# A change to a kernel

A Trainium2 kernel in raw Bass. Each change is traced through the code before it is run; then its result is given, and at the end why.

## The inputs

The reference program's inputs, by name, type and shape:

~~~text
L0_attn_x: float32 [2, 1024, 128]
L0_attn_Wq: float32 [6, 128, 128]
L0_attn_bq: float32 [6, 128]
L0_attn_Wk: float32 [6, 128, 128]
L0_attn_bk: float32 [6, 128]
L0_attn_Wv: float32 [6, 128, 128]
L0_attn_bv: float32 [6, 128]
L0_attn_Wo: float32 [6, 128, 128]
L0_attn_bo: float32 [6, 128]
L0_attn_W1: float32 [6, 128, 512]
L0_attn_b1: float32 [6, 512]
L0_attn_W2: float32 [6, 512, 128]
L0_attn_b2: float32 [6, 128]
L0_attn_ln1_g: float32 [6, 128]
L0_attn_ln1_b: float32 [6, 128]
L0_attn_ln2_g: float32 [6, 128]
L0_attn_ln2_b: float32 [6, 128]
L0_attn_lnf_g: float32 [128]
L0_attn_lnf_b: float32 [128]
L0_ffn_kernel: float32 [128, 128]
L0_ffn_bias: float32 [128]
L0_ffn_a: float32 [128, 16]
L0_ffn_b: float32 [16, 128]
~~~

## The kernel

This version passes the check below. Parts that the changes do not touch are left out, as marked.

~~~python
from contextlib import ExitStack
from itertools import groupby
import concourse.bass as bass
from concourse import mybir
F32 = mybir.dt.float32
F16 = mybir.dt.float16
BF16 = mybir.dt.bfloat16
ALU = mybir.AluOpType
ACT = mybir.ActivationFunctionType
AX_X = mybir.AxisListType.X
P = 128
L, B, T, D, HID, NH = 6, 2, 1024, 128, 512, 16
HD = D // NH
SETS = 4
AHEAD = 8
# ... lines 16 to 19 left out
TB = T // P
HC = HID // P
KROWS = 101
MSCALE = 256.0
SCALE = float(HD) ** -0.5
# ... lines 25 to 27 left out
def plan_chunks():
# ... lines 29 to 31 left out
    plan, at = [], 0
    for f, q0, n in pieces:
        plan.append((at // BANK, at % BANK, f, q0, n))
        at += n
    return plan
PLAN = plan_chunks()
CHUNKS = PLAN[-1][0] + 1
# ... lines 39 to 47 stand in the diff
        runs.append((free, len(list(run))))
    names = "abcdefgh"[:len(runs)]
    v = ap.rearrange(f"p ({' '.join(names)}) -> p {' '.join(names)}",
                     **{k: 1 << n for k, (_, n) in zip(names, runs)})
    return v[(slice(None),) + tuple(slice(None) if free else 0 for free, _ in runs)]
def packed(ap, f, bits):
    runs = [len(list(run)) for free, run in
            groupby([not (f >> i) & 1 for i in range(bits - 1, -1, -1)] + [True] * 5) if free]
    names = "abcdefgh"[:len(runs)]
    return ap.rearrange(f"p ({' '.join(names)}) -> p {' '.join(names)}",
                        **{k: 1 << n for k, n in zip(names, runs)})
# ... lines 59 to 90 stand in the diff
    for s in range(SETS):
        for c in range(CHUNKS):
            i = at((s, c)) + LAG
            if s:
                i = max(i, places[s - 1, CHUNKS - 1] + EVAC + c // 2)
            if places:
                i = max(i, last)
            places[s, c] = last = i
    return places
def value_moves(i):
    j = 2 * (i - END_AT - VALUES_AT)
    return (j, j + 1) if 0 <= j < CHUNKS else ()
def work_uses(cur, tail, nxt):
    uses = [[] for _ in FLOW]
    first = first_passes(cur, tail, nxt)
    if tail:
# ... lines 107 to 109 left out
        for g in range(2):
            uses[at(AT_TURN_1) + g].append(("t1", g))
            uses[at(AT_TURN_2) + g].append(("t2", g))
        for i in range(2 * HC):
            uses[MLP_AT + i].append(("f1", i))
    for u in ([1, 2, 3] if cur else []) + ([0] if nxt else []):
        uses[first[u, CHUNKS - 1] + TURN_LAG].append(("turn", u))
        uses[first[u, CHUNKS - 1] + TURN_LAG + EXTRA_LAG].append(("e", u))
    for g in range(2):
        if cur:
            uses[at(AT_EM) + g].append(("em", g))
            uses[at(AT_MASKED) + g].append(("c", g))
        if nxt:
            uses[at(AT_PROJECT) + g].append(("q", g))
# ... lines 124 to 131 stand in the diff
    return s > 0 and c in POOL_LO
def lo_count(s, c, pool):
    return sum(by_pool(i, j) == pool for i in range(s + 1) for j in range(CHUNKS) if (i, j) <= (s, c))
def work_order(cur, tail, nxt):
    order = []
    for place in work_uses(cur, tail, nxt):
        for kind, i in place:
# ... lines 139 to 143 left out
def build(nc, x, wq, wk, wv, wo, w1, w2, acols, tcols, rows, lnf, fw, fbias, fa, fb,
          ident, masks, kextra, qextra, qrows, pos, nmask, out):
    with ExitStack() as ctx:
        def sb(name, shape, dt=F32):
            return ctx.enter_context(nc.sbuf_tensor(name, shape, dt))
# ... lines 149 to 158 left out
        xn = sb("xn", [P, TB, D])
# ... lines 160 to 162 left out
        csum = sb("csum", [P, T])
# ... lines 164 to 176 left out
        em = sb("em", [P, T])
        num = sb("num", [P, B, T])
        den = sb("den", [P, B, T])
        hid = sb("hid", [P, HC, T])
# ... lines 181 to 186 left out
        rows_sb = sb("rows_sb", [P, 6, D])
        lnf_sb = sb("lnf_sb", [P, 2, D])
        stats = sb("stats", [P, TB, 6])
# ... lines 190 to 195 stand in the diff
        masks_sb = sb("masks_sb", [P, 4 + 32 + 32])
        kext = sb("kext", [P, P], F16)
        nm = sb("nm", [P, T])
# ... lines 199 to 212 left out
        pre = sem("pre")
# ... lines 214 to 218 left out
        attn_w = (sem("attn_w0"), sem("attn_w1"))
        names = ["tail_w", "work_full", "work_free0", "work_free1", "hi_cast", "lo_cast",
                 "q_in0", "q_in1", "q_in2", "q_in3", "k_in0", "k_in1", "k_in2", "k_in3",
# ... lines 222 to 234 stand in the diff
            def __init__(self, cur, tail, nxt):
                self.order = work_order(cur is not None, tail is not None, nxt is not None)
            def bank(self, key):
                return work[:, self.order.index(key) % 2, :]
            def claim(self, eng, key):
                i = self.order.index(key)
                if i >= 2:
                    eng.wait_ge(work_free[i % 2], i // 2)
            def filled(self, eng, key):
                eng.wait_ge(work_full, self.order.index(key) + 1)
            def free(self, key):
                return work_free[self.order.index(key) % 2]
            def freed(self, eng, key):
                i = self.order.index(key)
                eng.wait_ge(work_free[i % 2], i // 2 + 1)
        def phases(eng, run):
            def end(n):
                eng.sem_inc(phase_in, 1)
                eng.wait_ge(phase_out, n)
                eng.sem_inc(phase_begun, 1)
# ... lines 255 to 257 left out
            end(2)
            with eng.Fori(0, L - 1) as l:
                run(1, 0, 0, l + 1)
                end(2 * l + 3)
                run(0, 1, 1, l + 1)
                end(2 * l + 4)
            run(1, 0, None, None)
            end(2 * L + 1)
            run(None, 1, None, None)
            end(2 * L + 2)
        def first_units(cur, nxt):
            return ([1, 2, 3] if cur is not None else []) + ([0] if nxt is not None else [])
# ... lines 270 to 279 stand in the diff
        pre_steps = (["amax", "amax_t", "amax_all", "amax_b", "scale", "q_div", "q_round", "q_clip",
                      "w_int4", "fat_t", "fat", "lora", "weff"])
        for which in ("in", "out"):
            for b in range(B):
                pre_steps += [f"{which}{b}_{s}" for s in ("mv", "rstd", "xn")]
# ... lines 285 to 299 left out
        def after(eng, step):
            eng.wait_ge(pre, NPRE[step])
        def prev(eng, step):
            if NPRE[step] > 1:
                eng.wait_ge(pre, NPRE[step] - 1)
        def value_block(j):
            a, i = divmod(j, 4)
            src = s2[32 * a:32 * a + 32, :, :].rearrange("p g (t s i d) -> p (g t) s i d", t=4, s=SETS, i=4)
            def place(part):
# ... lines 309 to 313 left out
        def _(sp):
            for dst, src in ((fw_sb[:], fw), (fa_sb[:], fa), (fb_sb[0:16, :], fb), (ident_sb[:], ident),
# ... lines 316 to 321 left out
                sp.dma_start(dst, src).then_inc(consts_in, 16)
            sp.dma_start(h[:], x.rearrange("b (t p) d -> p (b t) d", p=P)).then_inc(x_in, 16)
            sp.dma_start(hid[:, 0, :].rearrange("p (t d) -> p t d", t=TB),
                         pos.rearrange("(t p) d -> p t d", p=P)).then_inc(x_in, 16)
            def attn_weights(b, l):
                one = bass.ds(l, 1)
                for i, src in enumerate((wq, wk, wv)):
                    sp.dma_start(qkv_sb[:, b, i, :], src[one, :, :].rearrange("a p n -> (a p) n")).then_inc(attn_w[b], 16)
                sp.dma_start(acols_sb[:, b, :], acols[one, :, :].rearrange("a p n -> (a p) n")).then_inc(attn_w[b], 16)
            def restack(u, b):
                r = slice(32 * u, 32 * u + 32)
                for i, part in enumerate((0, 1, 0)):
                    sp.dma_start(kst[32 * i:32 * i + 32, u % 2, :], k_hl[r, part, :]).then_inc(k_in[u], 16)
                for i, part in enumerate((0, 0, 1)):
                    sp.dma_start(qs[32 * i:32 * i + 32, u, :], q_hl[r, part, :]).then_inc(q_in[u], 16)
            def run(cur, tail, nxt, nl, tl=None):
# ... lines 338 to 343 stand in the diff
                    one = bass.ds(tl, 1)
                    for dst, src in ((tcols_sb[:], tcols), (wo_sb[:], wo), (w1_sb[:], w1)):
                        sp.dma_start(dst, src[one, :, :].rearrange("a p n -> (a p) n")).then_inc(tail_w, 16)
                    sp.dma_start(rows_sb[:].rearrange("p r d -> p (r d)"),
                                 rows[one, :].rearrange("a n -> (a n)").partition_broadcast(P)).then_inc(tail_w, 16)
                    sp.dma_start(w2_sb[:], w2[one, :, :].rearrange("a (c p) n -> p (a c) n", p=P)).then_inc(tail_w, 16)
                if nxt is not None:
                    sp.wait_ge(lo_cast, 4)
                    restack(0, nxt)
                    restack(1, nxt)
            def clear(n):
                sp.wait_ge(phase_in, 4 * n)
                sp.sem_inc(cleared, 1)
                sp.sem_clear(range(S[names[0]].num, S[names[-1]].num + 1))
                sp.sem_inc(phase_out, 1)
# ... lines 359 to 371 left out
            for b in range(B):
                after(sp, f"out{b}_bias")
                sp.dma_start(out[b].rearrange("(t p) d -> p t d", p=P),
                             h[:, b * TB:(b + 1) * TB, :]).then_inc(stored, 16)
            sp.wait_ge(stored, 16 * B)
        @block.tensor
        def _(pe):
# ... lines 379 to 384 left out
            pe.transpose(work[0:1, 0, 0:P], qtmp[:, 0:1], ident_sb[:]).then_inc(pre, 1)
            after(pe, "amax_all")
            pe.matmul(work[:, 0, 0:1], one_row[0:1, :], qtmp[0:1, 1:2], start=True, stop=True).then_inc(pre, 1)
            after(pe, "w_int4")
            pe.transpose(work[0:16, 0, 0:P], fa_sb[:], ident_sb[:]).then_inc(pre, 1)
            after(pe, "fat")
            pe.matmul(work[:, 0, 0:D], fat[0:16, :], fb_sb[0:16, :], start=True, stop=True).then_inc(pre, 1)
            def half_ffn(which, b):
                for g in range(2):
                    prev(pe, f"{which}{b}_t{g}")
                    transposes(b, g, work[:, g, :]).then_inc(pre, 1)
                for g in range(2):
                    prev(pe, f"{which}{b}_f{g}")
                    for i in range(4):
                        mm = pe.matmul(work[:, g, i * P:(i + 1) * P],
                                       ht[:, (b * TB + 4 * g + i) * P:][:, 0:P], weff[:],
                                       start=True, stop=True)
                    mm.then_inc(pre, 1)
            for b in range(B):
                half_ffn("in", b)
                for g in range(2):
                    prev(pe, f"ln{b}_t{g}")
                    transposes(b, g, work[:, g, :]).then_inc(pre, 1)
            def run(cur, tb, nxt, nl):
# ... lines 409 to 415 stand in the diff
                        pe.wait_ge(attn_w[nxt], 64 * nl + 64)
                        if tb is not None:
                            pe.wait_ge(ht_ready, 4)
                    W.claim(pe, (kind, g))
                    pe.matmul(W.bank((kind, g)), qkv_sb[:, nxt, i, :], ht[:, nxt * T + g * BANK:][:, 0:BANK],
                              start=True, stop=True).then_inc(work_full, 1)
                def values():
                    if cur is not None:
                        pe.wait_ge(p_ready, SETS * CHUNKS)
                    for t in range(TB):
                        mm = pe.matmul(s2[:, t // 4, (t % 4) * P:(t % 4 + 1) * P], ht[:, nxt * T + t * P:][:, 0:P],
                                       qkv_sb[:, nxt, 2, :], start=True, stop=True)
                    mm.then_inc(v_ready, 1)
                def scores(u, c, dst, nrows, ready):
                    for at, f, q0, n in in_chunk(c):
                        q = qs[0:nrows, u, :]
                        rhs = q[:, q0:q0 + n] if f == 0 else queries(q, f, 5)
                        o = dst[:, at:at + n] if f == 0 else packed(dst[:, at:at + n], f, 5)
                        mm = pe.matmul(o, ks[0:nrows, u, f, :, :].rearrange("p s j -> p (s j)"), rhs,
# ... lines 435 to 442 stand in the diff
                        pe.wait_ge(s1_free, n - 1)
                    scores(u, c, s1[:, c % 2, :], KROWS, s1_ready)
                def second_pass(u, c):
                    n = u * CHUNKS + c
# ... lines 447 to 451 left out
                def weigh(u, c):
                    n = u * CHUNKS + c
# ... lines 454 to 459 left out
                    for k, weights in enumerate((high, plo[:, n % BUFS, :])):
                        for at, f, q0, cnt in in_chunk(c):
                            pr = weights[:, at:at + cnt]
# ... lines 463 to 470 left out
                                mm = pe.matmul(queries(sums[0:96, g * BANK:(g + 1) * BANK], f & 15, 4), lhs,
                                               packed(part, f & 15, 4), start=False, stop=True,
                                               skip_group_check=True)
# ... lines 474 to 480 stand in the diff
                    mm.then_inc(work_full, 1)
                def extras(u):
                    pe.wait_ge(mx_ready, first.index(u) + 1)
                    W.claim(pe, ("e", u))
                    o = W.bank(("e", u))
                    for t in range(TB):
                        r = slice(96, P) if t < 4 else slice(64, 96)
# ... lines 488 to 515 left out
                def turn(k, g):
                    pe.wait_ge(xn_ready, k)
                    W.claim(pe, (f"t{k}", g))
                    transposes(tb, g, W.bank((f"t{k}", g))).then_inc(work_full, 1)
                def mlp_1(i):
                    g, c = divmod(i, HC)
                    pe.wait_ge(ht_ready, g + 1)
                    W.claim(pe, ("f1", i))
                    pe.matmul(W.bank(("f1", i)), w1_sb[:, c * P:(c + 1) * P],
                              ht[:, tb * T + g * BANK:][:, 0:BANK], start=True, stop=True).then_inc(work_full, 1)
                def mlp_2(t):
                    g, i = divmod(t, 4)
                    pe.wait_ge(hid_ready, HC * (g + 1))
                    if i == 0:
                        W.claim(pe, ("f2", g))
                    for c in range(HC):
                        mm = pe.matmul(W.bank(("f2", g))[:, i * P:(i + 1) * P], hid[:, c, t * P:(t + 1) * P],
# ... lines 533 to 540 stand in the diff
                    for u, c in passes[i]:
                        first_pass(u, c)
                    if cur is not None:
                        for u, c in weigh_at[i]:
                            weigh(u, c)
                    for use, k in uses[i]:
# ... lines 547 to 550 left out
                        if use == "em":
# ... lines 552 to 558 left out
                        if use == "f1":
# ... lines 560 to 564 left out
                        if use == "q":
                            project(0, "q", k)
                        if use == "k":
# ... lines 568 to 576 stand in the diff
                half_ffn("out", b)
        @block.scalar
        def _(act):
            def run(cur, tb, nxt, nl):
                W = Work(cur, tb, nxt)
                first = first_units(cur, nxt)
                lasts = first_passes(cur is not None, tb is not None, nxt is not None)
                e_at = {u: lasts[u, CHUNKS - 1] + TURN_LAG + EXTRA_LAG for u in first}
                def cast_hi(i, kind, dst, g):
                    if i == 0 and g == 0:
                        act.wait_ge(attn_w[nxt], 64 * nl + 64)
                    W.filled(act, (kind, g))
# ... lines 589 to 603 stand in the diff
                    n = u * CHUNKS + c
                    if n >= BUFS:
                        act.wait_ge(pv_done, n - BUFS + 1)
                    act.wait_ge(s2_ready, n + 1)
                    used = sum(x[-1] for x in in_chunk(c))
                    act.activation(probs[:, n % BUFS, 0:used], s2[:, c % 2, 0:used], ACT.Exp,
                                   scale=SCALE).then_inc(p_ready, 1)
                def take_sums(u):
                    act.wait_ge(pv_done, (u + 1) * CHUNKS)
                    r = slice(32 * u, 32 * u + 32)
                    act.copy(num[r, cur, :], sums[32:64, :]).then_inc(pv_evac, 1)
                    act.copy(den[r, cur, :], sums[64:96, :]).then_inc(pv_evac, 1)
                def extras(u):
                    W.filled(act, ("e", u))
                    n = first.index(u)
                    act.copy(qs[96:P, u, 0:BANK], W.bank(("e", u))[96:P, :])
                    act.copy(qs[96:P, u, BANK:T], W.bank(("e", u))[64:96, :]).then_inc(ext_done, 1)
                    act.wait_ge(ext_done, n + 1)
                    act.sem_inc(W.free(("e", u)), 1)
                def turned(k, g):
                    key = (f"t{k}", g)
                    W.filled(act, key)
                    act.activation(ht[:, tb * T + g * BANK:][:, 0:BANK], W.bank(key), ACT.Identity,
                                   bias=tcols_sb[:, 2 * k + 4:2 * k + 5],
# ... lines 628 to 633 stand in the diff
                        act.wait_ge(tail_w, 80)
                    act.activation(num[:, tb, :], num[:, tb, :], ACT.Identity, bias=bv_col,
                                   scale=1.0).then_inc(att_ready, 1)
                def gelu(i):
                    g, c = divmod(i, HC)
                    W.filled(act, ("f1", i))
                    act.activation(hid[:, c, g * BANK:(g + 1) * BANK], W.bank(("f1", i)), ACT.Gelu,
                                   bias=tcols_sb[:, 1 + c:2 + c], scale=1.0).then_inc(hid_ready, 1)
                    act.wait_ge(hid_ready, i + 1)
                    act.sem_inc(W.free(("f1", i)), 1)
                def masked_weights(g):
                    W.filled(act, ("em", g))
                    act.activation(em[:, g * BANK:(g + 1) * BANK], W.bank(("em", g)), ACT.Exp,
                                   scale=SCALE * MSCALE).then_inc(W.free(("em", g)), 1)
                def masked_sums(g):
                    W.filled(act, ("c", g))
                    act.copy(csum[:, g * BANK:(g + 1) * BANK], W.bank(("c", g))).then_inc(W.free(("c", g)), 1)
                def place_values(j):
                    if j == 0:
                        act.wait_ge(v_ready, 1)
                        if cur is not None:
# ... lines 655 to 663 stand in the diff
                    if tb is not None and place[0] == "f1":
                        gelu(place[1])
                    for u, c in passes[i]:
                        copy_scores(u, c)
                    if cur is not None:
                        for u in range(SETS):
                            if i == weigh_places[u, CHUNKS - 1] + 1:
                                take_sums(u)
                        if i - at(AT_EM) in (0, 1):
                            masked_weights(i - at(AT_EM))
                        if i - at(AT_MASKED) in (0, 1):
                            masked_sums(i - at(AT_MASKED))
                    for u in first:
                        if i == e_at[u] + 1:
                            extras(u)
# ... lines 679 to 684 stand in the diff
                            turned(2, i - at(AT_TURN_2))
                    if nxt is not None:
                        if i - at(AT_PROJECT) in (0, 1):
                            cast_hi(0, "q", q_hl, i - at(AT_PROJECT))
                        if i - at(AT_PROJECT) in (2, 3):
                            cast_hi(1, "k", k_hl, i - at(AT_PROJECT) - 2)
                        for j in value_moves(i):
                            place_values(j)
                if cur is not None:
                    act.wait_ge(pv_evac, 2 * SETS)
                    for g in range(2):
                        W.freed(act, ("c", g))
# ... lines 697 to 699 left out
        def _(pool):
            steps = [0]
            def done(ins):
                steps[0] += 1
# ... lines 704 to 721 stand in the diff
                    pool.wait_ge(pv_done, n - BUFS + 1)
                    pool.wait_ge(p_ready, n + 1)
                    used = sum(x[-1] for x in in_chunk(c))
# ... lines 725 to 735 stand in the diff
                        done(pool.tensor_tensor(rows_sb[:, 3, :], rows_sb[:, 3, :], rows_sb[:, 1, :], ALU.add))
                    hb = h[:, tb * TB:(tb + 1) * TB, :]
                    done(pool.tensor_tensor(hb, hb, rows_sb[:, 0:1, :].to_broadcast([P, TB, D]), ALU.add))
# ... lines 739 to 745 stand in the diff
                    done(pool.tensor_tensor(hb, xn[:], rows_sb[:, 2 + 2 * k:3 + 2 * k, :].to_broadcast([P, TB, D]), ALU.mult))
                    done(pool.tensor_tensor(hb, hb, rows_sb[:, 3 + 2 * k:4 + 2 * k, :].to_broadcast([P, TB, D]), ALU.add))
                    pool.sem_inc(h_ready, 1)
                def subset_sums(bit):
                    src = ht[:, cur * T:(cur + 1) * T] if bit == 0 else ysub[:]
# ... lines 751 to 753 left out
                        pool.tensor_copy(vy[:, :, 0, :], vs[:, :, 0, :])
                    done(pool.tensor_tensor(vy[:, :, 1, :], vs[:, :, 1, :], vs[:, :, 0, :], ALU.add))
                def complements():
# ... lines 757 to 763 stand in the diff
                        if place[0] in range(SETS) and by_pool(*place):
                            split_weights(*place)
                        if place in AT_BITS[:-1]:
# ... lines 767 to 772 stand in the diff
                        if place == AT_NORM_1:
                            affine(0)
                        if i == at(AT_STATS_2) + 1:
                            norm(1)
                        if place == AT_NORM_2:
# ... lines 778 to 780 left out
            steps[0] = 0
# ... lines 782 to 786 left out
        def _(dve):
            steps = [0]
            def done(ins):
                steps[0] += 1
                ins.then_inc(dve_step, 1)
                dve.wait_ge(dve_step, steps[0])
            def tile_stats(b):
                for t in range(TB):
                    ins = dve.bn_stats(stats[:, t, :], h[:, b * TB + t, :])
                done(ins)
                for t in range(TB):
                    ins = dve.bn_aggr(mv[:, t, :], stats[:, t, :])
                return ins
            def normalize(src):
                for t in range(TB):
                    ins = dve.tensor_scalar(xn[:, t, :], src[:, t, :], mv[:, t, 0:1], rstd[:, t:t + 1],
                                            ALU.subtract, ALU.mult)
                return ins
            dve.wait_ge(consts_in, 16 * 14)
            done(dve.memset(one_row[:], 1.0))
            dve.tensor_reduce(qtmp[:, 0:1], fw_sb[:], AX_X, ALU.max, apply_absolute_value=True).then_inc(pre, 1)
            after(dve, "amax_t")
            dve.tensor_reduce(qtmp[0:1, 1:2], work[0:1, 0, 0:P], AX_X, ALU.max).then_inc(pre, 1)
            after(dve, "amax_b")
            dve.tensor_scalar(qtmp[:, 2:3], work[:, 0, 0:1], 1.0 / 7.0, None, ALU.mult).then_inc(pre, 1)
            after(dve, "scale")
            done(dve.reciprocal(qtmp[:, 3:4], qtmp[:, 2:3]))
            dve.tensor_scalar(weff[:], fw_sb[:], qtmp[:, 3:4], None, ALU.mult).then_inc(pre, 1)
            after(dve, "q_div")
            dve.tensor_scalar(weff[:], weff[:], 12582912.0, None, ALU.add).then_inc(pre, 1)
            after(dve, "q_round")
            done(dve.tensor_scalar(weff[:], weff[:], 12582912.0, -8.0, ALU.subtract, ALU.max))
            dve.tensor_scalar(weff[:], weff[:], 7.0, None, ALU.min).then_inc(pre, 1)
            after(dve, "q_clip")
            dve.tensor_scalar(weff[:], weff[:], qtmp[:, 2:3], None, ALU.mult).then_inc(pre, 1)
            after(dve, "fat_t")
            dve.tensor_copy(fat[0:16, :], work[0:16, 0, 0:P]).then_inc(pre, 1)
            after(dve, "lora")
            dve.tensor_tensor(weff[:], work[:, 0, 0:D], weff[:], ALU.add).then_inc(pre, 1)
            def tile_norm(name, b):
                tile_stats(b).then_inc(pre, 1)
                after(dve, f"{name}_rstd")
                normalize(h[:, b * TB:(b + 1) * TB, :]).then_inc(pre, 1)
            def turned(name, b):
                for g in range(2):
                    after(dve, f"{name}_t{g}")
                    dve.tensor_copy(ht[:, b * T + g * BANK:][:, 0:BANK], work[:, g, :]).then_inc(pre, 1)
            def half_ffn(which, b):
# ... lines 835 to 838 left out
                for g in range(2):
                    after(dve, f"{which}{b}_f{g}")
                    hg = h[:, b * TB + 4 * g:b * TB + 4 * g + 4, :].rearrange("p t d -> p (t d)")
                    dve.scalar_tensor_tensor(hg, work[:, g, :], 0.5, hg, ALU.mult, ALU.add).then_inc(pre, 1)
                after(dve, f"{which}{b}_fs1")
                dve.tensor_tensor(hb, hb, fbias_sb[:].unsqueeze(1).to_broadcast([P, TB, D]), ALU.add).then_inc(pre, 1)
# ... lines 845 to 847 left out
            for b in range(B):
# ... lines 849 to 854 left out
                dve.tensor_copy(hb, xn[:]).then_inc(pre, 1)
                turned(f"ln{b}", b)
            done(dve.tensor_copy(ident_h[:], ident_sb[:]))
            done(dve.memset(vb[:], 0.0))
            done(dve.tensor_copy(ident_b[:], ident_sb[:]))
            for s in range(SETS):
                done(dve.tensor_copy(vb[:, s, :, 64:96], head_block.unsqueeze(1).to_broadcast([P, G, 32])))
            for i in range(SETS):
                done(dve.tensor_copy(ks[96:P, i, :, :, :].rearrange("p g s j -> p g (s j)"),
                                     kext[96:P, :].unsqueeze(1).to_broadcast([32, G, P])))
            dve.sem_inc(pre, 1)
            dve.sem_clear(dve_step)
            def run(cur, tb, nxt, nl):
# ... lines 868 to 874 stand in the diff
                    if n == 0:
                        dve.wait_ge(attn_w[nxt], 64 * nl + 64)
                    c = slice(g * BANK, (g + 1) * BANK)
                    dve.wait_ge(hi_cast, n + 1)
                    dve.scalar_tensor_tensor(dst[:, 1, c], W.bank((kind, g)), acols_sb[:, nxt, n // 2:n // 2 + 1],
                                             dst[:, 0, c], ALU.add, ALU.subtract).then_inc(lo_cast, 1)
                    dve.wait_ge(lo_cast, n + 1)
                    dve.sem_inc(W.free((kind, g)), 1)
                def spread_keys(u):
                    dve.wait_ge(k_in[u], 48)
                    for i in range(SETS):
                        ins = dve.tensor_scalar(ks[0:96, u, :, i, :],
                                                kst[0:96, u % 2, :].rearrange("p (g j) -> p g j", g=G),
# ... lines 888 to 898 stand in the diff
                        n += 1
                def split_weights(u, c):
                    n = u * CHUNKS + c
# ... lines 902 to 904 left out
                    used = sum(x[-1] for x in in_chunk(c))
# ... lines 906 to 908 left out
                def add_sums(u):
                    dve.wait_ge(pv_evac, 2 * u + 1)
                    r = slice(32 * u, 32 * u + 32)
                    dve.tensor_tensor(num[r, cur, :], sums[0:32, :], num[r, cur, :], ALU.add).then_inc(num_sum, 1)
                def row_max(u):
                    W.filled(dve, ("turn", u))
                    done(dve.tensor_reduce(mt[:], W.bank(("turn", u)).bitcast(BF16).rearrange("p (th j) -> p th j", j=32),
                                           AX_X, ALU.max))
                    dve.sem_inc(W.free(("turn", u)), 1)
                    v = mx[:, :, 5:9]
# ... lines 919 to 936 stand in the diff
                    W.filled(dve, key)
                    hg = h[:, tb * TB + 4 * g:tb * TB + 4 * g + 4, :].rearrange("p t d -> p (t d)")
                    done(dve.tensor_tensor(hg, W.bank(key), hg, ALU.add))
# ... lines 940 to 955 stand in the diff
                    for u in first:
                        if i == row_at[u]:
                            row_max(u)
                    for u, c in passes[i]:
                        if c >= 2:
                            running_max(u, c)
                    if cur is not None:
                        for u in range(SETS):
                            if i == weigh_places[u, CHUNKS - 1] + 2:
                                add_sums(u)
                    for u in stacks(cur, nxt):
# ... lines 967 to 984 stand in the diff
                            cast_lo(n, "qk"[n // 2], (q_hl, k_hl)[n // 2], n % 2)
                        for j in value_moves(i):
                            low_values(j)
                if cur is not None:
# ... lines 989 to 994 stand in the diff
                hb = h[:, b * TB:(b + 1) * TB, :]
                prev(dve, f"fin{b}_mv")
                tile_norm(f"fin{b}", b)
                after(dve, f"fin{b}_xn")
                done(dve.tensor_tensor(xn[:], xn[:], lnf_sb[:, 0:1, :].to_broadcast([P, TB, D]), ALU.mult))
                dve.tensor_tensor(hb, xn[:], lnf_sb[:, 1:2, :].to_broadcast([P, TB, D]), ALU.add).then_inc(pre, 1)
                after(dve, f"fin{b}_h")
                dve.tensor_tensor(hb, hb, x1[:, b * TB:(b + 1) * TB, :], ALU.add).then_inc(pre, 1)
# ... lines 1003 to 1056 left out
~~~

## The check

Each version is built for the chip and then run in the instruction-level simulator with its race detector on. The run must end, and the outputs must be finite and agree with the reference within bounds. A version can fail by a data race, a semaphore race, a deadlock, NaN or inf, wrong values, a read of memory that it has not written, or a refusal by the build. The simulator fills memory that was never written with NaN and refuses most reads of bytes that still belong to an earlier tile. The race detector takes semaphore waits and drains, with what follows from them, as order. Queue order serves between TensorE's matmuls and transposes, except in the row-tile case below; on another engine it does not order a compute instruction's write after an earlier compute instruction's read, whatever the distance. It also counts as data races, when nothing orders them, two engines on one PSUM bank and 32-partition quadrant, reads included; two matmuls from different row tiles of one tiling mode into one bank and quadrant; and two Pool instructions in which different Q7 cores both read or both write the same 16 partitions, the cores being counted from each operand's start partition. A wait on an engine's compute instruction covers its earlier compute instructions. Most reads of SBUF or PSUM bytes last written under another tensor's name are refused, padding included.

## Change 1, to the kernel above

~~~diff
--- before.py
+++ after.py
@@ -39,9 +39,8 @@
 NMAX = len(PLAN) - 2
 def in_chunk(c):
     return [x[1:] for x in PLAN if x[0] == c]
-def max_steps(k):
-    s, c = divmod(k, CHUNKS - 2)
-    return s * NMAX + sum(x[0] <= c + 2 for x in PLAN) - 2
+def max_steps(stream, n):
+    return sum(len(in_chunk(c)) for u, c in [x for x in stream if x[1] >= 2][:n])
 def queries(ap, f, bits):
     runs = []
     for free, run in groupby([not (f >> i) & 1 for i in range(bits - 1, -1, -1)] + [True] * 5):
@@ -59,32 +58,35 @@
 LAG = 2
 EVAC = 4
 FLOW = [(s, c) for s in range(SETS) for c in range(CHUNKS)]
-MLP_AT = FLOW.index((1, 5))
+MLP_AT = FLOW.index((1, 7))
 FLOW[MLP_AT:MLP_AT] = [("f1", i) for i in range(2 * HC)]
 END_AT = len(FLOW)
-FLOW += [("end", i) for i in range(CHUNKS + 8)]
-AT_RATIO, AT_BIAS, AT_OUTPUT, AT_STATS_1 = (0, 1), (0, 8), (0, 10), (0, 11)
-AT_NORM_1, AT_TURN_1 = (0, 15), (1, 2)
-AT_MLP_2, AT_STATS_2, AT_NORM_2, AT_TURN_2 = (1, 6), (1, 14), (2, 1), (2, 4)
-AT_EM, AT_MASKED, AT_PROJECT = (2, 14), (3, 0), (2, 6)
-START_0 = (2, 14)
-AT_BITS = [(0, 6), (0, 7), (0, 8), (0, 9), (1, 0), (1, 2), (1, 3), (1, 5), (1, 9), (1, 11), (1, 12)]
+FLOW += [("end", i) for i in range(CHUNKS + AHEAD)]
+AT_INVERSE, AT_RATIO, AT_BIAS, AT_OUTPUT, AT_STATS_1 = (0, 4), (0, 12), (0, 13), (0, 14), (0, 15)
+AT_NORM_1, AT_TURN_1 = (1, 3), (1, 5)
+AT_MLP_2, AT_STATS_2, AT_NORM_2, AT_TURN_2 = (1, 7), (1, 15), (2, 3), (2, 5)
+AT_PROJECT, AT_EM, AT_MASKED = (2, 7), (2, 14), (3, 0)
+START_0 = (3, 0)
+AT_BITS = [(0, 2), (0, 4), (0, 6), (0, 8), (0, 10), (0, 12), (1, 0), (1, 4), (1, 8), (1, 12), (2, 0)]
+AT_CLIP, AT_WEIGH_C, AT_COUNT = (3, 3), (3, 7), (3, 11)
 VALUES_AT = 2
 TURN_LAG = 2
-ROW_LAG, EXTRA_LAG = 2, 4
-POOL_LO = (2, 6, 10, 14)
+ROW_LAG, EXTRA_LAG = 1, 3
+POOL_LO = (1, 5, 9, 13)
 def at(place):
     return FLOW.index(place)
 def first_passes(cur, tail, nxt):
     places = {}
     if cur:
-        free = [-1] * AHEAD + [i for i in range(END_AT) if tail or FLOW[i][0] != "f1"]
-        for n, x in enumerate((u, c) for u in (1, 2, 3) for c in range(CHUNKS)):
-            places[x] = free[n]
+        free = [i for i in range(END_AT) if tail or FLOW[i][0] != "f1"]
+        chunks = [(1, c) for c in range(AHEAD, CHUNKS)] + [(u, c) for u in (2, 3) for c in range(CHUNKS)]
+        places.update(zip(chunks, free))
     if nxt:
         start = at(START_0) if cur else END_AT
         for c in range(CHUNKS):
             places[0, c] = start + c
+        for c in range(AHEAD):
+            places[1, c] = max(start + CHUNKS, END_AT) + c
     return places
 def products():
     places = {}
@@ -124,8 +126,9 @@
             uses[at(AT_PROJECT) + 2 + g].append(("k", g))
     return uses
 def spread_places(first):
-    places = {u: first[u, 0] - 2 for u in (2, 3, 0) if (u, 0) in first}
-    if 0 in places:
+    places = {u: first[u, 0] - 4 for u in (2, 3) if (u, 0) in first}
+    if (0, 0) in first:
+        places[0] = first[0, 0] - 1
         places[1] = first[0, 0] + 4
     return places
 def by_pool(s, c):
@@ -190,6 +193,8 @@
         mv = sb("mv", [P, TB, 2])
         rstd = sb("rstd", [P, TB])
         mhalf = sb("mhalf", [P, TB])
+        minus_mean = sb("minus_mean", [P, TB])
+        inverse = sb("inverse", [P, P])
         ident_sb = sb("ident_sb", [P, P])
         ident_h = sb("ident_h", [P, P], F16)
         ident_b = sb("ident_b", [P, P], BF16)
@@ -222,13 +227,15 @@
                  "stack_ready", "s1_ready", "s1_free", "max_step", "mx_ready", "ext_done",
                  "s2_ready", "p_ready", "lo_dve", "lo_pool", "pv_done", "pv_evac", "num_sum", "vb_hi", "vb_lo",
                  "y_ready", "dve_step", "pool_step", "em_min", "den_ready", "att_ready", "xn_ready",
-                 "rstd_ready", "mv_ready", "ht_ready", "h_ready", "hid_ready", "ratio_ready", "v_ready"]
+                 "rstd_ready", "mv_ready", "ht_ready", "h_ready", "hid_ready", "ratio_ready", "v_ready", "c_added",
+                 "inverse_in", "inverted", "inverse_out"]
         S = {n: sem(n) for n in names}
         (tail_w, work_full, work_free0, work_free1, hi_cast, lo_cast, q_in0, q_in1, q_in2, q_in3,
          k_in0, k_in1, k_in2, k_in3, stack_ready, s1_ready, s1_free, max_step, mx_ready, ext_done, s2_ready,
          p_ready, lo_dve, lo_pool, pv_done, pv_evac, num_sum, vb_hi, vb_lo, y_ready, dve_step, pool_step,
          em_min, den_ready, att_ready, xn_ready, rstd_ready, mv_ready, ht_ready, h_ready,
-         hid_ready, ratio_ready, v_ready) = (S[n] for n in names)
+         hid_ready, ratio_ready, v_ready, c_added,
+         inverse_in, inverted, inverse_out) = (S[n] for n in names)
         work_free = (work_free0, work_free1)
         q_in, k_in = (q_in0, q_in1, q_in2, q_in3), (k_in0, k_in1, k_in2, k_in3)
         class Work:
@@ -270,10 +277,11 @@
         def stacks(cur, nxt):
             return ([2, 3] if cur is not None else []) + ([0, 1] if nxt is not None else [])
         def passes_at(cur, tb, nxt):
-            places = {i: [] for i in range(-1, len(FLOW))}
-            for x, i in first_passes(cur is not None, tb is not None, nxt is not None).items():
+            places = {i: [] for i in range(len(FLOW))}
+            stream = first_passes(cur is not None, tb is not None, nxt is not None)
+            for x, i in stream.items():
                 places[i].append(x)
-            return places
+            return places, list(stream)
         weigh_places = products()
         weigh_at = {i: [x for x, j in weigh_places.items() if j == i] for i in range(len(FLOW))}
         NPRE = {}
@@ -338,6 +346,12 @@
                 if cur is not None:
                     restack(2, cur)
                     restack(3, cur)
+                if tail is not None:
+                    sp.wait_ge(den_ready, 1)
+                    sp.dma_start(inverse[:], den[0:P:HD, tail, :]).then_inc(inverse_in, 16)
+                    sp.wait_ge(inverted, 1)
+                    for d in range(HD):
+                        sp.dma_start(den[d:P:HD, tail, :], inverse[:]).then_inc(inverse_out, 16)
                 if nxt is not None:
                     attn_weights(nxt, nl)
                 if tail == 0:
@@ -409,7 +423,7 @@
                 W = Work(cur, tb, nxt)
                 first = first_units(cur, nxt)
                 stack = stacks(cur, nxt)
-                passes = passes_at(cur, tb, nxt)
+                passes, stream = passes_at(cur, tb, nxt)
                 uses = work_uses(cur is not None, tb is not None, nxt is not None)
                 def project(i, kind, g):
                     if i == 0 and g == 0:
@@ -435,8 +449,8 @@
                                        start=True, stop=True)
                     mm.then_inc(ready, 1)
                 def first_pass(u, c):
-                    n = first.index(u) * CHUNKS + c
-                    if c == 0 and u != 1:
+                    n = stream.index((u, c))
+                    if c == 0:
                         pe.wait_ge(q_in[u], 48)
                         pe.wait_ge(stack_ready, stack.index(u) + 1)
                     if n >= 2:
@@ -474,7 +488,8 @@
                     mm.then_inc(pv_done, 1)
                 def turn_max(u):
                     W.claim(pe, ("turn", u))
-                    pe.wait_ge(max_step, (first.index(u) + 1) * NMAX)
+                    k = [x for x in stream if x[1] >= 2].index((u, CHUNKS - 1))
+                    pe.wait_ge(max_step, max_steps(stream, k + 1))
                     o = W.bank(("turn", u)).bitcast(BF16)
                     for t in range(TB):
                         mm = pe.transpose(o[:, t * P:(t + 1) * P], mrun[:, u % 2, t * P:(t + 1) * P], ident_b[:])
@@ -533,8 +548,6 @@
                                        w2_sb[:, c, :], start=(c == 0), stop=(c == HC - 1))
                     if i == 3:
                         mm.then_inc(work_full, 1)
-                for u, c in passes[-1]:
-                    first_pass(u, c)
                 for i, place in enumerate(FLOW):
                     if cur is not None and place[0] in range(SETS):
                         second_pass(*place)
@@ -568,9 +581,6 @@
                             project(1, "k", k)
                     if nxt is not None and i == END_AT:
                         values()
-                if nxt is not None:
-                    pe.wait_ge(q_in[1], 48)
-                    pe.wait_ge(stack_ready, len(stack))
             after(pe, "consts")
             phases(pe, run)
             for b in range(B):
@@ -589,15 +599,14 @@
                     act.activation(dst[:, 0, g * BANK:(g + 1) * BANK], W.bank((kind, g)), ACT.Identity,
                                    bias=acols_sb[:, nxt, i:i + 1], scale=1.0).then_inc(hi_cast, 1)
                 def copy_scores(u, c):
-                    n = first.index(u) * CHUNKS + c
                     used = sum(x[-1] for x in in_chunk(c))
-                    act.wait_ge(s1_ready, n + 1)
+                    act.wait_ge(s1_ready, stream.index((u, c)) + 1)
                     if c < 2:
                         dst = mrun[:, u % 2, c * BANK:(c + 1) * BANK]
                     else:
-                        k = first.index(u) * (CHUNKS - 2) + c - 2
+                        k = [x for x in stream if x[1] >= 2].index((u, c))
                         if k >= 3:
-                            act.wait_ge(max_step, max_steps(k - 3))
+                            act.wait_ge(max_step, max_steps(stream, k - 2))
                         dst = sc[:, k % 3, 0:used]
                     act.copy(dst, s1[:, c % 2, 0:used]).then_inc(s1_free, 1)
                 def exp_scores(u, c):
@@ -628,6 +637,12 @@
                                    scale=tcols_sb[:, 2 * k + 3:2 * k + 4]).then_inc(ht_ready, 1)
                     act.wait_ge(ht_ready, 2 * k - 1 + g)
                     act.sem_inc(W.free(key), 1)
+                def norm(k):
+                    act.wait_ge(rstd_ready, k + 1)
+                    for t in range(TB):
+                        ins = act.activation(xn[:, t, :], h[:, tb * TB + t, :], ACT.Identity,
+                                             bias=minus_mean[:, t:t + 1], scale=rstd[:, t:t + 1])
+                    ins.then_inc(xn_ready, 1)
                 def value_bias():
                     act.wait_ge(ratio_ready, 1)
                     if tb == 0:
@@ -655,9 +670,7 @@
                             act.wait_ge(pv_done, SETS * CHUNKS)
                     src, place = value_block(j)
                     act.copy(place(0), src).then_inc(vb_hi, 1)
-                passes = passes_at(cur, tb, nxt)
-                for u, c in passes[-1]:
-                    copy_scores(u, c)
+                passes, stream = passes_at(cur, tb, nxt)
                 for i, place in enumerate(FLOW):
                     if cur is not None and place[0] in range(SETS):
                         exp_scores(*place)
@@ -679,6 +692,10 @@
                     if tb is not None:
                         if place == AT_BIAS:
                             value_bias()
+                        if place == AT_NORM_1:
+                            norm(0)
+                        if place == AT_NORM_2:
+                            norm(1)
                         if i - at(AT_TURN_1) in (0, 1):
                             turned(1, i - at(AT_TURN_1))
                         if i - at(AT_TURN_2) in (0, 1):
@@ -704,18 +721,18 @@
                 ins.then_inc(pool_step, 1)
                 pool.wait_ge(pool_step, steps[0])
             pool.memset(mhalf[:], -0.5)
-            def rsqrt(src_ready, out_sem, wait_val):
-                src_ready()
+            def rsqrt(out_sem):
                 done(pool.tensor_scalar(rstd[:], mv[:, :, 1], EPS, None, ALU.add))
                 pool.tensor_tensor(rstd[:], rstd[:], mhalf[:], ALU.pow).then_inc(out_sem, 1)
             def outer_rsqrt(name):
                 prev(pool, f"{name}_rstd")
-                rsqrt(lambda: None, pre, None)
+                rsqrt(pre)
             for b in range(B):
                 outer_rsqrt(f"in{b}")
                 outer_rsqrt(f"ln{b}")
             pool.sem_clear(pool_step)
             def run(cur, tb, nxt, nl):
+                W = Work(cur, tb, nxt)
                 steps[0] = 0
                 def split_weights(u, c):
                     n = u * CHUNKS + c
@@ -725,11 +742,19 @@
                     w = probs[:, n % BUFS, 0:used]
                     high = w.bitcast(BF16).rearrange("p (n two) -> p n two", two=2)[:, :, 1]
                     pool.tensor_tensor(plo[:, n % BUFS, 0:used], w, high, ALU.subtract).then_inc(lo_pool, 1)
-                def finish_attention():
+                def clip():
+                    W.freed(pool, ("em", 0))
+                    W.freed(pool, ("em", 1))
                     done(pool.tensor_scalar(em[:], em[:], 1.0, None, ALU.min))
-                    pool.sem_inc(em_min, 1)
-                    done(pool.tensor_tensor(hid[:, 0, :], em[:], nm[:], ALU.mult))
-                    pool.tensor_tensor(den[:, tb, :], den[:, tb, :], hid[:, 0, :], ALU.add).then_inc(den_ready, 1)
+                def weigh_c():
+                    W.freed(pool, ("c", 0))
+                    W.freed(pool, ("c", 1))
+                    done(pool.tensor_tensor(csum[:], csum[:], em[:, ::-1], ALU.mult))
+                def count_masked():
+                    done(pool.tensor_tensor(em[:], em[:], nm[:], ALU.mult))
+                def add_masked():
+                    pool.tensor_tensor(den[:, tb, :], den[:, tb, :], em[:], ALU.add).then_inc(den_ready, 1)
+                    pool.tensor_tensor(num[:, tb, :], num[:, tb, :], csum[:, ::-1], ALU.add).then_inc(c_added, 1)
                 def residual_bias():
                     if tb == 0:
                         pool.wait_ge(tail_w, 80)
@@ -739,7 +764,11 @@
                     pool.sem_inc(h_ready, 1)
                 def norm(k):
                     pool.wait_ge(mv_ready, k + 1)
-                    rsqrt(lambda: None, rstd_ready, None)
+                    done(pool.tensor_scalar(minus_mean[:], mv[:, :, 0], -1.0, None, ALU.mult))
+                    rsqrt(pool_step)
+                    steps[0] += 1
+                    pool.wait_ge(pool_step, steps[0])
+                    pool.tensor_tensor(minus_mean[:], minus_mean[:], rstd[:], ALU.mult).then_inc(rstd_ready, 1)
                 def affine(k):
                     hb = h[:, tb * TB:(tb + 1) * TB, :]
                     pool.wait_ge(xn_ready, k + 1)
@@ -757,7 +786,7 @@
                     done(pool.tensor_copy(ylast[:], ysub[:, T - 1:T]))
                     pool.tensor_scalar(ysub[:], ysub[:], -1.0, ylast[:], ALU.mult, ALU.add).then_inc(y_ready, 1)
                 if tb is not None:
-                    finish_attention()
+                    add_masked()
                     residual_bias()
                 for i, place in enumerate(FLOW):
                     if cur is not None:
@@ -767,6 +796,12 @@
                             subset_sums(AT_BITS.index(place))
                         if place == AT_BITS[-1]:
                             complements()
+                        if place == AT_CLIP:
+                            clip()
+                        if place == AT_WEIGH_C:
+                            weigh_c()
+                        if place == AT_COUNT:
+                            count_masked()
                     if tb is not None:
                         if i == at(AT_STATS_1) + 1:
                             norm(0)
@@ -868,7 +903,7 @@
                 W = Work(cur, tb, nxt)
                 first = first_units(cur, nxt)
                 steps[0] = 0
-                passes = passes_at(cur, tb, nxt)
+                passes, stream = passes_at(cur, tb, nxt)
                 lasts = first_passes(cur is not None, tb is not None, nxt is not None)
                 row_at = {u: lasts[u, CHUNKS - 1] + TURN_LAG + ROW_LAG for u in first}
                 def cast_lo(n, kind, dst, g):
@@ -888,11 +923,11 @@
                                                 head_of_row[0:96, i:i + 1], None, ALU.mult)
                     ins.then_inc(stack_ready, 1)
                 def running_max(u, c):
-                    dve.wait_ge(s1_free, first.index(u) * CHUNKS + c + 1)
-                    k = first.index(u) * (CHUNKS - 2) + c - 2
-                    n = max_steps(k - 1) if k else 0
+                    dve.wait_ge(s1_free, stream.index((u, c)) + 1)
+                    k = [x for x in stream if x[1] >= 2].index((u, c))
+                    n = max_steps(stream, k)
                     for at, f, q0, cnt in in_chunk(c):
-                        if k or n:
+                        if n:
                             dve.wait_ge(max_step, n)
                         m = queries(mrun[:, u % 2, :], f, 5)
                         dve.tensor_tensor(m, packed(sc[:, k % 3, at:at + cnt], f, 5), m, ALU.max).then_inc(max_step, 1)
@@ -919,18 +954,13 @@
                     done(dve.scalar_tensor_tensor(v, mt[:].rearrange("p (t h) -> p t h", h=4), -1.0 / MSCALE,
                                                   floor_q.rearrange("p (t h) -> p t h", h=4), ALU.mult, ALU.min))
                     dve.tensor_copy(mxe[:, :, u, :, :], v.unsqueeze(3).to_broadcast([P, TB, 4, HD])).then_inc(mx_ready, 1)
-                def ratio(c):
-                    if c == 0:
-                        dve.wait_ge(em_min, 1)
-                        done(dve.tensor_tensor(csum[:], csum[:], em[:, ::-1], ALU.mult))
-                    if c == 1:
-                        done(dve.tensor_tensor(num[:, tb, :], num[:, tb, :], csum[:, ::-1], ALU.add))
-                    if 2 <= c < 6:
-                        dve.wait_ge(den_ready, 1)
-                        q = slice((c - 2) * T // 4, (c - 1) * T // 4)
-                        done(dve.reciprocal(den[:, tb, q], den[:, tb, q]))
-                    if c == 6:
-                        dve.tensor_tensor(num[:, tb, :], num[:, tb, :], den[:, tb, :], ALU.mult).then_inc(ratio_ready, 1)
+                def invert():
+                    dve.wait_ge(inverse_in, 16)
+                    dve.reciprocal(inverse[:], inverse[:]).then_inc(inverted, 1)
+                def ratio():
+                    dve.wait_ge(c_added, 1)
+                    dve.wait_ge(inverse_out, 16 * HD)
+                    dve.tensor_tensor(num[:, tb, :], num[:, tb, :], den[:, tb, :], ALU.mult).then_inc(ratio_ready, 1)
                 def add_product(k, g):
                     dve.wait_ge(h_ready, k + 1)
                     key = (("o", "f2")[k], g)
@@ -940,16 +970,10 @@
                     dve.sem_inc(W.free(key), 1)
                     if g == 1:
                         tile_stats(tb).then_inc(mv_ready, 1)
-                def norm(k):
-                    dve.wait_ge(rstd_ready, k + 1)
-                    normalize(h[:, tb * TB:(tb + 1) * TB, :]).then_inc(xn_ready, 1)
                 def low_values(j):
                     src, place = value_block(j)
                     dve.wait_ge(vb_hi, 4 * (j // 4) + 4)
                     dve.tensor_tensor(place(1), src, place(0), ALU.subtract).then_inc(vb_lo, 1)
-                for u, c in passes[-1]:
-                    if c >= 2:
-                        running_max(u, c)
                 for i, place in enumerate(FLOW):
                     if cur is not None and place[0] in range(SETS) and not by_pool(*place):
                         split_weights(*place)
@@ -967,18 +991,16 @@
                         if i == spread_places(lasts)[u]:
                             spread_keys(u)
                     if tb is not None:
-                        if i < CHUNKS:
-                            ratio(i - at(AT_RATIO))
+                        if place == AT_INVERSE:
+                            invert()
+                        if place == AT_RATIO:
+                            ratio()
                         if i - at(AT_STATS_1) in (0, 1):
                             add_product(0, i - at(AT_STATS_1))
-                        if place == AT_NORM_1:
-                            norm(0)
                         if i == at(AT_MLP_2) + 4:
                             add_product(1, 0)
                         if place == AT_STATS_2:
                             add_product(1, 1)
-                        if place == AT_NORM_2:
-                            norm(1)
                     if nxt is not None:
                         n = i - at(AT_PROJECT)
                         if n in range(4):
@@ -989,6 +1011,7 @@
                     dve.wait_ge(num_sum, SETS)
                 if nxt is not None:
                     dve.wait_ge(vb_lo, CHUNKS)
+                    dve.wait_ge(max_step, max_steps(stream, len(stream)))
             phases(dve, run)
             steps[0] = 0
             for b in range(B):
~~~

### Trace

1. The diff in order.
- `max_steps(stream, n)` now counts maxima along a list.
- `FLOW` places move. Unit 1's first 8 chunks of first pass move to the end of the phase before.
- `spread_places` gets new lags.
- New SBUF tensors `minus_mean` and `inverse`. New semaphores `c_added`, `inverse_in`, `inverted`, `inverse_out`.
- `passes_at` also returns the stream.
- SP moves 16 rows of `den` into `inverse` and back 8 times.
- PE and ACT count their waits for `s1`, `sc` and `mrun` by stream. ACT takes over `norm`.
- Pool computes `minus_mean`, clips `em`, weighs `csum`, and adds to `den` and `num`.
- DVE gets `invert` and a short `ratio`, loses `norm`, and ends with a wait on `max_step`.

2. Places. `FLOW` is (0,0..15) at 0-15, (1,0..6) at 16-22, f1 at 23-30, (1,7..15) at 31-39, set 2 at 40-55, set 3 at 56-71, end at 72-95 (CHUNKS 16, matching the 16 value blocks). With cur, 40 chunks (1,8..15), (2,·), (3,·) sit at 0-39 with a tail; without one they skip 23-30 and end at 47. Next: (0,c) at 56-71 and (1,0..7) at 72-79; without cur, 72-87 and 88-95. The last index, 95, exists. Turns and extras of unit 0 end at 73/76, or at 89/92 with the ACT copy at 93. All fit.

3. Does the `s1` bank still agree with the count n? The bank is `c % 2`, n the stream index. (1,8) is n=0; (2,0) is 8; (0,0) is 40; (1,0) is 56, all even. `s1_free >= n-1` therefore still names the same bank's previous copy. A new phase starts with no wait at n=0 and 1, so the old copies must be over: DVE ends on `max_steps(stream, len(stream))`, and each of those maxima followed `s1_free`, up to (1,7). Without nxt, turn 3 waits for the maxima. Closed.

4. `sc` slots: for k=3, `max_steps(stream, k - 2)` counts chunk 0, the previous user of slot 0. For a middle k=10 it counts through chunk 7, the same slot. The DVE end wait also frees the slots across phases. `if n:` skips only the first piece of a phase; for (1,8) `mrun[:,1]` was last written by DVE before the barrier, covered by that same wait.

5. Carrying half of unit 1 over: does another unit overwrite `mrun[:,1]`? Unit 3 turns at 41 (49 without tail), (1,0) comes at 72, and unit 3's next start is 24 or later, after turn 1 at 9. ACT's copy waits on a PE matmul issued after the transposes. Every phase with nxt is followed by one with cur equal to it; the last with cur, `run(1, 0, None, None)`, carries nothing out.

6. Waits of unit 1: `if c == 0` now covers u=1, at (1,0) in the nxt phase, with `stack.index(1)+1` = 4 (2 without cur). This replaces the removed closing waits on `q_in[1]` and `stack_ready`. Chunks (1,8..) rely on the barrier, which PE joins after them.

7. Key spreads with a tail: places 4, 20, 55, 60. The restack of units 0 and 1 follows `lo_cast` 4 at place 50, after DVE's spreads of 2 and 3 and PE's last second pass of set 1 at 39. `qs`, `ks` and `kst` are therefore free. In the no-tail phase the spreads are 4 and 28, also before 50.

8. Could the work banks deadlock? Order near the MLP: f1_2, turn2 (25), f1_3, f1_4, f1_5, e2 (28), f1_6, f1_7, f2_0 (31). f1_4 at 27 needs turn2 freed by DVE at 26; f1_7 at 30 needs e2 freed by ACT at 29; neither consumer needs a later PE place. No-tail: q0, q1, turn3, k0 (49), k1 (50): k1 needs DVE's `row_max` at 50, which stands before that iteration's `cast_lo`. No cycle appears.

9. `den` inversion. Pool increments `den_ready`; SP reads rows 0, 8, ..., 120: 16 x 1024 values, exactly 128 x 128, in row order. The shapes differ while the counts match; whether the builder takes that is not printed, and the Trainium skill does not say. DVE waits `inverse_in` 16 and signals `inverted`; SP then writes `den[d:P:HD]` for d = 0..7, restoring the order. The skill's DMA page says a full increment means all data landed; DVE waits 16*8 = 128, the total of all eight. Partition stepping is in dim 0. The eight rows of a head hold the same denominator, as `head_block` with HD = 8 suggests (its lines are left out).

10. Does SP's wait for `inverted` starve Pool's `tail_w`? Pool signals `den_ready` before `residual_bias` waits for 80. DVE reaches place 4 on set 0 alone, where `s > 0` keeps Pool out of the splits. SP then loads the tail weights. No cycle.

11. `em` and `csum` live across the phase. Pool clips at 59 after `W.freed` of both em banks, weighs at 63, counts at 67, each through `done`. Next phase `add_masked` reads them. ACT rewrites `em` at 54: could it overtake that read? ACT waited `ratio_ready` at 13, DVE waited `c_added`, and that increment covers the earlier `den` add. The order holds. Algebra: csum times reversed clipped em, the same product as before, is taken before em is multiplied by `nm`.

12. ACT's `norm`. bias = -mean*rstd and scale = rstd give (h-mean)*rstd, the form the skill's ScalarE page gives for ACTIVATE. Pool waits on `pool_step` between the dependent operations, `steps[0] += 1` matching the increment of `rsqrt(pool_step)`. Is `xn` overwritten in norm(1) too early? Pool's affine(0) precedes rstd_ready 2, and ACT itself waited for the transposes. `rstd` and `minus_mean` are rewritten only after affine(0) waited `xn_ready`. `h` changes in between only through Pool's affine and the DVE add after `h_ready` 2. `mv` is rewritten after that same wait.

13. Semaphores at the clear: the four new names lie inside the cleared range, and each has a waiter reaching its final value: DVE for `c_added`, `inverse_in`, `inverse_out`, SP for `inverted`. `den_ready` is waited by SP. SBUF grows by 544 bytes per partition. All new engine operands are SBUF with unit partition step.

14. Weighing: no race, hang or wrong value follows from the printed lines. The riskiest new access is ACT's rewrite of `em` and `csum`, closed by `ratio_ready` behind `dve.wait_ge(c_added, 1)`. The remaining doubt is the reshaping DMA at the build. The forecast is a pass.

Verdict before the run: it passes the check (chance of passing: 77 in 100).

### Result

The version passed the check.

## Why change 1 passed

A near version failed with a semaphore race:

~~~text
SemaphoreRace: SP (I-87) clears semaphore 127:max_step from 38 to 0 but is not ordered after these increments of it, which may then land after it:
  DVE (I-7881) (incremented it to 38)
~~~

From that version to this one:

~~~diff
--- before.py
+++ after.py
@@ -1012,4 +1012,5 @@
                 if nxt is not None:
                     dve.wait_ge(vb_lo, CHUNKS)
+                    dve.wait_ge(max_step, max_steps(stream, len(stream)))
             phases(dve, run)
             steps[0] = 0
~~~

The weak point is the end of a phase that prepares the next one. `places[1, c] = max(start + CHUNKS, END_AT) + c` now puts unit 1's first 8 chunks last; without `cur` that is places 88 to 95. Their maxima increment `max_step`, but unit 1's `turn_max` comes only in the next phase. SP meanwhile runs `sp.sem_clear(...)` over all the names, once `phase_in` is full.

The rule comes from the message: a phase's increment of a cleared semaphore must be ordered before the clear that ends the phase. `running_max` waits, before each piece, only for earlier ones, so the last is unobserved. DVE's `vb_lo` wait does not cover it: without `cur` the last `low_values` is at place 81.

The near version lacks only `dve.wait_ge(max_step, max_steps(stream, len(stream)))`, and there the increment to 38 is unordered with SP's clear. A phase with both `cur` and `nxt` has at least 8+14+14+14+6 = 56 maxima, and one without `nxt` ends on unit 3's turn, so the clear is likely that of the phase without `cur`. The added wait makes DVE see the full count before its `sem_inc(phase_in, 1)`.

In the kernel before the change, the last unit's `turn_max` waited `(first.index(u) + 1) * NMAX`, every maximum of the phase.

The trace in hindsight. Steps 3 and 4 came nearest to the deciding line: they use DVE's closing `max_step` wait, but only for the `s1` banks, the `sc` slots and `mrun`. Step 13 tests only the four new semaphores and `den_ready` against the clear, so the count that the near version broke, `max_step`, was never put against `sp.sem_clear`. The pass was reached with that risk closed by a line cited for another purpose.

Step 9 left open whether the DMA between 16 by 1024 and 128 by 128 would build; the pass settles that it builds and runs in the simulator, not on a chip (not run). Its claim of equal denominators per head rested on left-out lines; the passing values agree with it.

To carry over. When compute work moves past the last wait on its semaphore in a phase whose semaphores are cleared at the end, check that some engine waits for the final count, or for a later compute instruction of the same engine, before it reports the phase done, or that the incrementing engine drains before its own report.
